# A change to a kernel

A Trainium2 kernel in raw Bass. Each change is traced through the code before it is run; then its result is given, and at the end why.

## The inputs

From the reference program:

~~~python
kernel_name = 'mk_conv_preact_d2_conv_nchw256_r4_df77d2'
~~~

The reference program's inputs, by name, type and shape:

~~~text
x: float32 [8, 64, 16, 16]
L0_conv_in_proj_w: float32 [324, 64]
L0_conv_conv_w: float32 [128, 4]
L0_conv_conv_b: float32 [128]
L0_conv_dt_bias: float32 [4]
L0_conv_A_log: float32 [4]
L0_conv_D: float32 [4]
L0_conv_norm_w: float32 [64]
L0_conv_out_proj_w: float32 [64, 128]
L0_conv_se_w1: float32 [16, 64]
L0_conv_se_b1: float32 [16]
L0_conv_se_w2: float32 [64, 16]
L0_conv_se_b2: float32 [64]
L1_conv_bn1_g: float32 [64]
L1_conv_bn1_b: float32 [64]
L1_conv_bn1_m: float32 [64]
L1_conv_bn1_v: float32 [64]
L1_conv_conv1_w: float32 [64, 64, 3, 3]
L1_conv_bn2_g: float32 [64]
L1_conv_bn2_b: float32 [64]
L1_conv_bn2_m: float32 [64]
L1_conv_bn2_v: float32 [64]
L1_conv_conv2_w: float32 [64, 64, 3, 3]
L1_conv_threshold: float32 [1]
~~~

## The kernel

This version passes the check below. Parts that the changes do not touch are left out, as marked.

~~~python
from contextlib import ExitStack
import numpy as np
import concourse.bass as bass
from concourse import mybir
ALU = mybir.AluOpType
ACT = mybir.ActivationFunctionType
AX = mybir.AxisListType
F32 = mybir.dt.float32
BF16 = mybir.dt.bfloat16
P = 128
BATCH, CH, SIDE = 8, 64, 16
TOK = SIDE * SIDE
HALF_B = BATCH // 2
COLS = HALF_B * TOK
BANK = 512
HEADS, HDIM, NST, TAPS = 4, 16, 32, 4
CHUNK = 64
# ... lines 18 to 28 left out
_z = (1 + np.cos(np.pi * (np.arange(64) + 0.5) / 64)) / 18
_s = np.sqrt(_z)
SERIES = [float(c) for c in np.polyfit(_z, np.arctanh(_s) / _s, 4)]
V_CBX, V_CBB, V_CBC = 4, 9, 14
V_D, V_NW = 15, 16
V_G1, V_B1, V_M1, V_V1 = 17, 18, 19, 20
V_G2, V_B2, V_M2, V_V2 = 21, 22, 23, 24
V_SB1, V_SB2 = 25, 26
V_TH = 27
# ... lines 38 to 45 stand in the diff
A_N = 208
# ... lines 47 to 53 stand in the diff
        def sem(name):
            return ctx.enter_context(nc.semaphore(name))
        x_sb = sb("x_sb", [P, HALF_B, TOK])
        wa_sb = sb("wa_sb", [P, A_N])
        wb_sb = sb("wb_sb", [P, B_N])
        vc = sb("vc", [P, V_N])
        cs = sb("cs", [P, K_N])
        w1n = sb("w1n", [P, W33])
        w1t = sb("w1t", [P, W33])
        w2t = sb("w2t", [P, W33])
        ident = cs[:, K_ID:K_ID + P]
# ... lines 65 to 82 stand in the diff
        csilu = sb("csilu", [P, 2, TOK])
        dtx = sb("dtx", [P, IH])
        dta = sb("dta", [P, IH])
        dtb = sb("dtb", [P, IH])
# ... lines 87 to 98 left out
        after = sb("after", [P, P])
# ... lines 100 to 158 left out
        wmv = sb("wmv", [P, 2, 2])
        aw = sb("aw", [P, 2])
        mxs = sb("mxs", [1, CH])
        mxr = sb("mxr", [1, 1])
# ... lines 163 to 175 stand in the diff
        zero_bf, zero_dam, zero_xdz, zero_conv, zero_eps, masks_ready = (
            sem(n) for n in ("zero_bf", "zero_dam", "zero_xdz", "zero_conv", "zero_eps", "masks_ready"))
        sel_ready, delta_ready = sem("sel_ready"), sem("delta_ready")
        mv_ready, mv_act, msq_ready, gm_ready, var_ready, v0_ready, rstd_ready, nbias_ready, u_dve, u_act = (
            sem(n) for n in ("mv_ready", "mv_act", "msq_ready", "gm_ready", "var_ready", "v0_ready", "rstd_ready", "nbias_ready",
                             "u_dve", "u_act"))
        ones_ready, tap_ready, zero_u = (sem(n) for n in ("ones_ready", "tap_ready", "zero_u"))
        xs_proj, b_proj, c_proj, dt_proj, z_proj, z0_proj, x0_proj = (
            sem(n) for n in ("xs_proj", "b_proj", "c_proj", "dt_proj", "z_proj", "z0_proj", "x0_proj"))
        x_silu, b_silu, c_silu = (sem(n) for n in ("x_silu", "b_silu", "c_silu"))
        a_ready, dt_arg, dt_neg, dt_exp, dt_ready, da_ready, parts_ready = (
            sem(n) for n in ("a_ready", "dt_arg", "dt_neg", "dt_exp", "dt_ready", "da_ready", "parts_ready"))
        row_ready, rows_sb, sums_ready, lx_ready, dl_ready = (
            sem(n) for n in ("row_ready", "rows_sb", "sums_ready", "lx_ready", "dl_ready"))
        spread, scanned = sem("spread"), sem("scanned")
        silu_z, z0_silu, gated0 = sem("silu_z"), sem("z0_silu"), sem("gated0")
        g_half, g_ready, g_sb, m_ready = (sem(n) for n in ("g_half", "g_ready", "g_sb", "m_ready"))
        dt_wide, prefix_sums, lxb_ready, yd_zero, yd_ready, diag_ready = (
            sem(n) for n in ("dt_wide", "prefix_sums", "lxb_ready", "yd_zero", "yd_ready", "diag_ready"))
        xt_ready, bt_ready, bt_sb, xd_ready, x2_ready = (
            sem(n) for n in ("xt_ready", "bt_ready", "bt_sb", "xd_ready", "x2_ready"))
        s_ready, h_ready, yi_ready, ya_ready = (sem(n) for n in ("s_ready", "h_ready", "yi_ready", "ya_ready"))
        yg_ready, ysq_ready, ssq_ready, r0_ready, r2_ready, rq_ready, ygr_ready, yn_ready, o_ready = (
            sem(n) for n in ("yg_ready", "ysq_ready", "ssq_ready", "r0_ready", "r2_ready", "rq_ready", "ygr_ready", "yn_ready",
                             "o_ready"))
        osum_ready, osq_ready, oxs_ready, mom_ready = (
            sem(n) for n in ("osum_ready", "osq_ready", "oxs_ready", "mom_ready"))
        s4_ready, f1_ready, f1_sb, f2_ready, sg_ready, x1_ready = (
            sem(n) for n in ("s4_ready", "f1_ready", "f1_sb", "f2_ready", "sg_ready", "x1_ready"))
        onep_ready, res_ready, relu1, h1_ready, conv1, relu2, h2_ready, conv2, o_done = (
            sem(n) for n in ("onep_ready", "res_ready", "relu1", "h1_ready", "conv1", "relu2", "h2_ready", "conv2", "o_done"))
        a4_ready, aw_ready, mxr_ready, norm_ready, hard_ready, w_mm, w_copy, w_pool, w_act = (sem(n) for n in ("a4_ready", "aw_ready", "mxr_ready", "norm_ready", "hard_ready", "w_mm", "w_copy", "w_pool", "w_act"))
        std_ready, w_norm, w_int, wq_ready, bn_ready, norm_w_ready, abs_sum, act_sum, w_stats, bn1_ready = (
            sem(n) for n in ("std_ready", "w_norm", "w_int", "wq_ready", "bn_ready", "norm_w_ready", "abs_sum", "act_sum", "w_stats", "bn1_ready"))
        block = ctx.enter_context(nc.Block())
        tiles = [(j, b, k) for j in range(2) for b in range(2) for k in range(2)]
        def tile(j, b, k, h=0):
            return 8 * j + 4 * b + 2 * k + h
        def wide(ap, n):
            return ap.unsqueeze(2).broadcast_to([ap.shape[0], ap.shape[1], n])
        @block.sync
        def _(sp):
            sp.dma_start(x_sb[:, 0:2, :], x[:, 0:2, :]).then_inc(ld_x0, 16)
# ... lines 219 to 224 stand in the diff
            sp.dma_start(out[:, ROUNDS[0], :], o_sb[:, ROUNDS[0], :]).then_inc(st_out, 16)
            for m, b in enumerate((1, 3)):
                sp.wait_ge(o_done, m + 2)
                sp.dma_start(out[:, b, :], o_sb[:, b, :]).then_inc(st_out, 16)
            sp.wait_ge(st_out, 48)
        @block.tensor
        def _(pe):
            mul = nc.tensor.matmul
            def pair_stats(bank, col, turn):
# ... lines 234 to 236 left out
                mul(o, pair, mv[:, :, :], start=True, stop=False)
                pe.wait_ge(msq_ready, turn)
                mul(o[:, :, 1], pair, msq[:, :], start=False, stop=True).then_inc(gm_ready, 1)
            def keep_warm(count, bank=WARM):
                for _ in range(count):
                    mul(ps[:, bank, :], zbf[:, 0:P], zbf[:, :], start=True, stop=True)
            pe.wait_ge(zero_bf, 1)
            keep_warm(8)
            pe.wait_ge(ld_x0, 16)
            keep_warm(2)
            pe.wait_ge(ld_vec, 16)
            pair_stats(STAT, 0, 1)
# ... lines 249 to 255 stand in the diff
                    if b == 0:
                        pe.wait_ge(u_dve, j + 1)
                    else:
                        pe.wait_ge(u_act, j + 1)
                    for k in range(2):
                        col = HEADS * tile(j, b, k)
                        at = TAPS - 1 + P * k
                        last = mul(ps[:, DTB, col:col + 8], u[:, 2 * j + b, at:at + P], wa_sb[:, A_DT + 8 * j:A_DT + 8 * j + 8],
                                   start=False, stop=(j, b, k) == (1, 1, 1))
            last.then_inc(dt_proj, 1)
# ... lines 266 to 295 stand in the diff
            by_k = dtp[:, :].rearrange("p (m k e) -> p m k e", k=2, e=8)
            sums = ps[:, DTB, CHUNK:CHUNK + L_N]
            pairs = sums[:, L_2:L_N].rearrange("p (z m e) -> p z m e", z=2, e=8)
            mul(sums[:, L_1:L_1 + IH], after[:, :], dtp[:, :], start=True, stop=True)
            mul(pairs[:, 0], after2[:, :], by_k[:, :, 0, :], start=True, stop=True)
            mul(pairs[:, 1], after2[:, :], by_k[:, :, 0, :], start=True, stop=False)
            mul(pairs[:, 1], half_ones[:, 0:1].broadcast_to([P, P]), by_k[:, :, 1, :], start=False, stop=True).then_inc(sums_ready, 1)
            def prefix(j, *ts):
                for t in ts:
                    at = HEADS * (8 * j + 2 * t)
# ... lines 306 to 313 stand in the diff
                for c2 in range(2):
                    last = mul(ps[half(c2), SPREAD[1], CHUNK * g:CHUNK * g + CHUNK],
# ... lines 316 to 322 stand in the diff
                j, i4 = divmod(g, 4)
                o = ps[:, SPREAD[g % 2], :].rearrange("p (b h t) -> p b h t", b=2, t=CHUNK)
                for head in range(HEADS):
                    e = HEADS * i4 + head
                    for c2 in range(2):
                        last = mul(o[half(c2), :, head, :], hot[half(c2), e:e + 1].broadcast_to([CH, CH]), rows3[half(c2), 2 * j:2 * j + 2, :],
                                   start=True, stop=True, tile_position=(CH * c2, CH * c2))
                last.then_inc(spread, 1)
            def inner_products(p, b):
                s = slice(64 * p + 32 * b, 64 * p + 32 * b + 32)
                for j in range(2):
                    for c in range(4):
                        k, c2 = divmod(c, 2)
                        t = slice(CHUNK * c, CHUNK * c + CHUNK)
                        col = CHUNK * (4 * j + 2 * k + p)
                        last = mul(ps[half(c2), GB[b], col:col + CHUNK], bc[s, j, t], csilu[s, j, t],
                                   start=True, stop=True, tile_position=(s.start, CH * c2))
                last.then_inc(g_half if p == 0 else g_ready, 1)
            def x_to_tokens(j):
                pe.wait_ge(x_silu, j + 1)
                for b in range(2):
                    for k in range(2):
                        col = P * (2 * b + k)
                        last = nc.tensor.transpose(ps[:, XTB[j], col:col + P], xc[:, 2 * j + b, P * k:P * k + P], ident)
                last.then_inc(xt_ready, 1)
            def gate(bank, at, done):
                for h, j, p in halves:
                    last = mul(ps[half(p), bank[j], :], at[half(h), :], u[half(h), 2 * j:2 * j + 2, TAPS - 1:UP], start=True, stop=True,
                               tile_position=(CH * h, CH * p))
                last.then_inc(done, 1)
# ... lines 353 to 359 stand in the diff
            spread_rows(2)
            pe.wait_ge(dt_wide, 2)
# ... lines 362 to 374 stand in the diff
            spread_rows(7)
            for j in range(2):
# ... lines 377 to 383 stand in the diff
            pe.wait_ge(scanned, 8)
            pe.wait_ge(ld_wb, 16)
            gate(SPREAD, wb_sb[:, B_Z0:B_Z0 + CH], z0_proj)
            pe.wait_ge(c_silu, 1)
# ... lines 388 to 393 left out
            gate(SPREAD, wa_sb[:, A_Z:A_Z + CH], z_proj)
            pe.wait_ge(bt_sb, 1)
            pe.wait_ge(w_pool, 2)
            mul(ps[:, STAT, 112:114], half_ones, sc[:, 16:18], start=True, stop=True).then_inc(w_mm, 1)
            pe.wait_ge(x2_ready, 6)
            for j in range(2):
                for q in range(4):
                    p, b = divmod(q, 2)
                    o = ps[32 * q:32 * q + 32, HB, :].rearrange("p (c j e) -> p c j e", j=2, e=CH)[:, :, j, :]
                    for c in (1, 2):
                        mul(o[:, c], bt[:, 2 * j, q, :], x2b[:, c - 1, 2 * j + b, p, :], start=(j == 0 and c == 1), stop=False)
            for j in range(2):
                for q in range(4):
                    p, b = divmod(q, 2)
                    o = ps[32 * q:32 * q + 32, HB, :].rearrange("p (c j e) -> p c j e", j=2, e=CH)[:, :, j, :]
                    for c in (0, 2):
                        k = c // 2
                        last = mul(o[:, c], bt[0:CH, 2 * j + k, q, :], x2a[:, tile(j, b, k, p), :, :], start=False,
                                   stop=(j == 1 and c == 2), tile_position=(0, 32 * q))
            last.then_inc(s_ready, 1)
            def inside(j, b):
                for c2 in range(2):
                    s = half(c2)
                    for k in range(2):
                        for e in range(2):
                            for p in range(2):
                                for pr in range(2):
# ... lines 421 to 423 left out
                                    last = mul(ps[q0:q0 + 32, YA[j][c2], col:col + CHUNK], xdz[s, i, head, :, :], mm[s, i, head, :],
# ... lines 425 to 438 left out
            for j in range(2):
                for p in range(2):
                    for b in range(2):
                        q = 2 * p + b
                        s = slice(32 * q, 32 * q + 32)
                        for c in range(1, 4):
                            col = CHUNK * (4 * j + c)
                            last = mul(ps[half(p), YI[b], col:col + CHUNK], hc[s, c - 1, j, :],
                                       csilu[s, j, CHUNK * c:CHUNK * c + CHUNK], start=True, stop=True, tile_position=(32 * q, 64 * p))
                last.then_inc(yi_ready, 1)
            def gated_share(j):
                for b in range(2):
                    for p in range(2):
                        h = p ^ j
                        at = BANK * j + TOK * b
                        mul(ps[half(h), PO[2 * j + b], 0:TOK], wb_sb[half(p), B_O1:B_O1 + CH], g0[half(p), at:at + TOK],
                            start=True, stop=False, tile_position=(CH * p, CH * h))
            def squares(j):
                pe.wait_ge(ysq_ready, j + 1)
                for p in range(2):
                    last = mul(ps[half(p), SSQ[j], :], cs[half(p), K_HALF + CH * p:K_HALF + CH * p + CH],
                               ysq[half(p), BANK * j:BANK * j + BANK], start=True, stop=True, tile_position=(CH * p, CH * p))
                last.then_inc(ssq_ready, 1)
            def project(j, b):
                pe.wait_ge(yn_ready, 2 * j + b + 1)
                for p in range(2):
                    h = p ^ j
                    at = BANK * j + TOK * b
                    last = mul(ps[half(h), PO[2 * j + b], 0:TOK], wo2[half(p), :], yn[half(p), at:at + TOK],
                               start=False, stop=True, tile_position=(CH * p, CH * h))
                last.then_inc(o_ready, 1)
            def out_sums(j):
                for p in range(2):
# ... lines 472 to 474 left out
                    last = mul(ps[half(h), OSUM[j], 16:18], wo2[half(p), :], ysum[half(p), 2 * j:2 * j + 2],
                               start=False, stop=True, tile_position=(CH * p, CH * h))
                last.then_inc(osum_ready, 1)
# ... lines 478 to 506 left out
            mul(ps[0:32, SE[1], 0:4], wb_sb[:, B_F1:B_F1 + 32], s4[:, :], start=True, stop=True).then_inc(f1_ready, 1)
# ... lines 508 to 511 left out
            mul(ps[:, SE[1], 4:8], wb_sb[0:32, B_F2:B_F2 + P], f1[:, :], start=True, stop=True).then_inc(f2_ready, 1)
            keep_warm(4, CONV[0])
            pe.wait_ge(mom_ready, 4)
            mul(sums2, pair, mom[:, :, :], start=False, stop=True).then_inc(gm_ready, 1)
            keep_warm(16, CONV[0])
            def conv(turn, wk, src):
                for tap in range(9):
                    dy, dx = divmod(tap, 3)
                    for far in range(2):
                        b = turn + 2 * far
                        for row in (0, CH):
                            col = CH - row if far else row
                            last = mul(ps[col:col + CH, CONV[turn] + far, 0:TOK], wk[row:row + CH, tap, :],
                                       src[row:row + CH, b, dy:dy + SIDE, dx:dx + SIDE], start=(tap == 0), stop=(tap == 8),
                                       tile_position=(row, col))
                return last
# ... lines 528 to 532 left out
            for turn in range(2):
                pe.wait_ge(h2_ready, turn + 1)
                conv(turn, wk2, h2).then_inc(conv2, 1)
        @block.scalar
# ... lines 537 to 544 stand in the diff
            act.wait_ge(ld_x1, 16)
            go(wjunk[:, 0:TOK], x_sb[:, 3, :], ACT.Copy, scale=1.0 / TOK, accum_out=mv[:, 3, 0:1]).then_inc(mv_act, 1)
            go(wjunk[:, TOK:2 * TOK], x_sb[:, 3, :], ACT.Square, scale=1.0 / TOK ** 0.5, accum_out=mv[:, 3, 1:2]).then_inc(mv_act, 1)
            act.wait_ge(mv_act, 2)
# ... lines 549 to 555 stand in the diff
            def spread_of(c, w):
                act.wait_ge(act_sum, 3 * c + 1)
                go(wmv[:, c, 0:1], wsum[:, c:c + 1], ACT.Copy, scale=1.0 / W33).then_inc(act_sum, 1)
                go(wsum[:, 2 + c:3 + c], wsum[:, c:c + 1], ACT.Copy, scale=-1.0 / (W33 * W33 ** 0.5)).then_inc(act_sum, 1)
                act.wait_ge(act_sum, 3 * c + 3)
                go(wjunk[:, :], w[:, :], ACT.Square, scale=1.0 / W33 ** 0.5, bias=wsum[:, 2 + c:3 + c],
                   accum_out=wmv[:, c, 1:2]).then_inc(w_stats, 1)
            act.wait_ge(dt_proj, 1)
            go(dta[:, :], ps[:, DTB, 0:IH], ACT.Abs).then_inc(dt_neg, 1)
# ... lines 565 to 573 left out
            def spread_steps(j):
                h = slice(IH // 2 * j, IH // 2 * j + IH // 2)
                go(dtw[:, h, :], wide(dtp[:, h], HDIM), ACT.Copy).then_inc(dt_wide, 1)
# ... lines 577 to 579 left out
            go(lx[:, :], ps[:, DTB, CHUNK:CHUNK + L_N], ACT.Exp, scale=-1.0).then_inc(lx_ready, 1)
            act.wait_ge(w_mm, 1)
            go(sc[:, 0:1], ps[:, STAT, 0:1], ACT.Copy, scale=1.0 / W33)
            go(mxs[:, :], ps[0:1, STAT, 8:8 + CH], ACT.Copy).then_inc(w_copy, 1)
            spread_steps(1)
            def decay(j):
                act.wait_ge(prefix_sums, j + 1)
                go(lxb[:, BANK * j:BANK * j + BANK].rearrange("p (m t) -> p m t", m=2), ps[:, BC[0]:BC[0] + 2, TOK:2 * TOK],
# ... lines 588 to 594 left out
            go(sc[:, 1:2], ps[:, STAT, 80:81], ACT.Copy).then_inc(w_copy, 1)
            decay(1)
            act.wait_ge(b_proj, 1)
            go(bc[:, :, :], ps[:, BC[0]:BC[0] + 2, 0:TOK], ACT.Silu, bias=vc[:, V_CBB:V_CBB + 1]).then_inc(b_silu, 1)
            act.wait_ge(xs_proj, 1)
# ... lines 600 to 609 stand in the diff
            for j in range(2):
                go(sg0[:, BANK * j:BANK * j + BANK], ps[:, SPREAD[j], :], ACT.Silu).then_inc(z0_silu, 1)
            g_by_b = gsb[:, :, :].rearrange("p (j b i) t -> p b j (i t)", j=2, b=2)
            for b in range(2):
# ... lines 614 to 616 left out
            for j in range(2):
                go(sz[:, BANK * j:BANK * j + BANK], ps[:, SPREAD[j], :], ACT.Silu).then_inc(silu_z, 1)
            act.wait_ge(w_mm, 4)
            go(sc[:, 18:20], ps[:, STAT, 112:114], ACT.Copy).then_inc(w_copy, 1)
            act.wait_ge(s_ready, 1)
            go(hc[:, :, :, :].rearrange("p c j e -> p (c j e)"), ps[:, HB, 0:6 * CH], ACT.Copy).then_inc(h_ready, 1)
            go(preload[:, :], vc[:, V_V1:V_V1 + 1], ACT.Abs_reciprocal_sqrt)
# ... lines 624 to 626 left out
            def first_root(j):
                act.wait_ge(ssq_ready, j + 1)
                go(r0[:, BANK * j:BANK * j + BANK], ps[:, SSQ[j], :], ACT.Abs_reciprocal_sqrt, scale=1.0 / CH,
                   bias=epsc[:, :]).then_inc(r0_ready, 1)
# ... lines 631 to 640 left out
            def scaled_weights(c, w, ld):
                act.wait_ge(ld, 16)
                go(w[:, :], w[:, :], ACT.Relu, scale=sc[:, 40 + c:41 + c], bias=sc[:, 44 + c:45 + c]).then_inc(w_norm, 1)
# ... lines 644 to 658 left out
            go(f1[:, :], ps[0:32, SE[1], 0:4], ACT.Relu, scale=1.0 / TOK, bias=vc[0:32, V_SB1:V_SB1 + 1]).then_inc(f1_sb, 1)
# ... lines 660 to 662 left out
            go(sg[:, :], ps[:, SE[1], 4:8], ACT.Sigmoid, bias=vc[:, V_SB2:V_SB2 + 1]).then_inc(sg_ready, 1)
            scaled_weights(1, w2t, ld_w2t)
            act.wait_ge(a4_ready, 2)
            for b in (2, 3):
                go(qa[:, b, :], x1[:, b, :], ACT.Relu, scale=a4[:, b:b + 1], bias=b4[:, b:b + 1]).then_inc(relu1, 1)
            def residual_term(b):
                go(res[:, b, :], x1[:, b, :], ACT.Identity, scale=onep[:, b:b + 1], bias=nbias[:, b:b + 1]).then_inc(res_ready, 1)
            act.wait_ge(onep_ready, 1)
            act.wait_ge(nbias_ready, 2)
# ... lines 672 to 675 left out
            for turn in range(2):
                act.wait_ge(conv1, turn + 1)
                go(qc[:, turn, :], ps[:, CONV[turn], 0:TOK], ACT.Relu, scale=bnp[:, 2:3], bias=bnp[:, 3:4]).then_inc(relu2, 1)
# ... lines 679 to 681 left out
        def _(dve):
# ... lines 683 to 687 left out
            vec_ = nc.vector
            ts, tt, stt = vec_.tensor_scalar, vec_.tensor_tensor, vec_.scalar_tensor_tensor
            def channel_stats(turn):
                for b in range(3):
                    last = vec_.bn_aggr(mv[:, b, :], st[:, b, :])
                last.then_inc(mv_ready, 1)
                dve.wait_ge(mv_ready, turn)
                tt(msq[:, 0:3], mv[:, 0:3, 0], mv[:, 0:3, 0], ALU.mult).then_inc(msq_ready, 1)
            def group_stats(bank, col, turn):
                g = ps[:, bank, col:col + 2 * HALF_B].rearrange("p (b e) -> p b e", e=2)
                dve.wait_ge(gm_ready, turn)
                seal(vec_.tensor_copy(gmean[:, :], g[:, :, 0]))
                seal(stt(gvar[:, :], gmean[:, :], -1.0, gmean[:, :], ALU.mult, ALU.mult))
                stt(gvar[:, :], g[:, :, 1], EPS, gvar[:, :], ALU.add, ALU.add).then_inc(var_ready, 1)
# ... lines 702 to 710 stand in the diff
                    last = vec_.bn_stats(st[:, b, :], x_sb[:, b, :])
            seal(last)
            channel_stats(1)
            group_stats(STAT, 0, 1)
            dve.wait_ge(var_ready, 1)
            dve.wait_ge(v0_ready, 1)
            seal(stt(vt[:, :], gvar[:, :], -0.5, v0[:, :], ALU.mult, ALU.mult))
            seal(tt(vt[:, :], vt[:, :], v0[:, :], ALU.mult))
# ... lines 719 to 731 stand in the diff
            ts(dtx[:, :], ps[:, DTB, 0:IH], 0.0, None, ALU.max).then_inc(dt_arg, 1)
            dve.wait_ge(dt_exp, 1)
            seal(ts(dtz[:, :], dtb[:, :], 2.0, None, ALU.add))
            seal(vec_.reciprocal(dtz[:, :], dtz[:, :]))
            seal(tt(dta[:, :], dtb[:, :], dtz[:, :], ALU.mult))
            seal(tt(dtz[:, :], dta[:, :], dta[:, :], ALU.mult))
            seal(ts(dtp[:, :], dtz[:, :], SERIES[0], None, ALU.mult))
            for c in SERIES[1:-1]:
                seal(stt(dtp[:, :], dtp[:, :], c, dtz[:, :], ALU.add, ALU.mult))
            seal(stt(dtp[:, :], dtp[:, :], SERIES[-1], dta[:, :], ALU.add, ALU.mult))
            seal(stt(dt[:, :], dtp[:, :], 2.0, dtx[:, :], ALU.mult, ALU.add))
            dve.wait_ge(a_ready, 1)
            tt(dtp[:, :].rearrange("p (i h) -> p i h", h=HEADS), dt[:, :].rearrange("p (i h) -> p i h", h=HEADS),
               aexp[:, :].unsqueeze(1).broadcast_to([P, TILES, HEADS]), ALU.mult).then_inc(dt_ready, 1)
# ... lines 746 to 750 left out
            seal(vec_.tensor_copy(damp[:, :, 0, :], d))
            seal(tt(r3, d, damp[:, :, 0, :], ALU.subtract))
            seal(vec_.tensor_copy(damp[:, :, 1, :], r3))
            tt(damp[:, :, 2, :], r3, damp[:, :, 1, :], ALU.subtract).then_inc(parts_ready, 1)
            dve.wait_ge(row_ready, 1)
            vec_.tensor_copy(rows3[:, :, :], ps[0:SELK, SPREAD[1], 0:256].rearrange("p (g t) -> p g t", t=CHUNK)).then_inc(rows_sb, 1)
            dve.wait_ge(w_copy, 1)
            vec_.tensor_reduce(mxr[:, :], mxs[:, :], AX.X, ALU.max).then_inc(mxr_ready, 1)
            def products(g):
                dve.wait_ge(spread, g + 1)
                dst = ell[:, g // 4, g % 4, :, :, :].rearrange("p b h t -> p (b h t)")
                vec_.tensor_tensor_scan(dst, ps[:, SPREAD[g % 2], :], delta[:, :], 0.0, ALU.mult, ALU.add).then_inc(scanned, 1)
# ... lines 763 to 766 left out
            tt(sc[:, 8:9], sc[:, 2:3], vc[:, V_TH:V_TH + 1], ALU.is_gt).then_inc(hard_ready, 1)
# ... lines 768 to 776 left out
            def dt_x(j):
                dve.wait_ge(xt_ready, j + 1)
                src = ps[:, XTB[j], :].rearrange("p (i r e d) -> p i r e d", r=2, e=2, d=HDIM)
                for e in range(2):
                    i8 = slice(8 * j, 8 * j + 8)
                    tt(xdz_v[:, i8, :, e, e, :], src[:, :, :, e, :],
                       dt_v[:, i8, :, e].unsqueeze(3).broadcast_to([P, 8, 2, HDIM]), ALU.mult).then_inc(xd_ready, 1)
            def x_to_end(j):
# ... lines 785 to 788 left out
                for z in range(2):
                    tt(x2b[:, z, 2 * j:2 * j + 2, :, :].rearrange("p b h (e d) -> p b (h e) d", d=HDIM), x_t[:, :, 0],
                       dl23[:, z, 2 * j:2 * j + 2, :].unsqueeze(3).broadcast_to([P, 2, 8, HDIM]), ALU.mult).then_inc(x2_ready, 1)
# ... lines 792 to 796 left out
            def blocks(j, b):
                i4 = slice(8 * j + 4 * b, 8 * j + 4 * b + 4)
                g = gsb[:, i4, :].unsqueeze(2).broadcast_to([P, 4, HEADS, CHUNK])
                tt(mm[:, i4, :, :], ell[:, j, :, b, :, :], g, ALU.mult).then_inc(m_ready, 1)
            def decayed(j):
                at = slice(BANK * j, BANK * j + BANK)
                later = lambda ap: ap.rearrange("p (b t) -> p b t", b=2)[:, :, CHUNK:TOK]
                dve.wait_ge(yi_ready, 2)
                tt(later(yd[:, at]), ps[:, YI[0]:YI[0] + 2, TOK * j + CHUNK:TOK * j + TOK], later(lxb[:, at]), ALU.mult).then_inc(yd_ready, 1)
            def gated_y(j):
                at = slice(BANK * j, BANK * j + BANK)
# ... lines 808 to 814 left out
                tt(yg[:, at], y1[:, at], sz[:, at], ALU.mult).then_inc(yg_ready, 1)
# ... lines 816 to 818 left out
            def integer_weights(w, wk):
                ts(wk[:, :, :].rearrange("p a c -> p (a c)"), w[:, :], MAGIC, LEVELS / 2, ALU.subtract, ALU.subtract).then_inc(wq_ready, 1)
            def gate_product(b):
                at = slice(TOK * b, TOK * b + TOK)
# ... lines 823 to 826 left out
            def times_root(j):
                at = slice(BANK * j, BANK * j + BANK)
                dve.wait_ge(r0_ready, j + 1)
                tt(ygr[:, at], yg[:, at], r0[:, at], ALU.mult).then_inc(ygr_ready, 1)
            def root_error(j):
                at = slice(BANK * j, BANK * j + BANK)
                dve.wait_ge(r2_ready, j + 1)
                stt(rq[:, at], ps[:, SSQ[j], :], CH * EPS, r2[:, at], ALU.add, ALU.mult).then_inc(rq_ready, 1)
            def normalize(j, b):
                at = slice(BANK * j + TOK * b, BANK * j + TOK * b + TOK)
# ... lines 837 to 875 left out
            vec_.tensor_copy(s4[:, :].rearrange("p (j b) -> p j b", j=2), ps[:, OSUM[0]:OSUM[1] + 1:OSUM[1] - OSUM[0], 16:18]).then_inc(s4_ready, 1)
# ... lines 877 to 879 left out
            def residual(b):
                stt(x1[:, b, :], ps[:, PO[b], 0:TOK], sg[:, b:b + 1], x_sb[:, b, :],
                    ALU.mult, ALU.add).then_inc(x1_ready, 1)
            dve.wait_ge(s4_ready, 1)
            ts(mo[:, :, 0], s4[:, :], 1.0 / TOK, None, ALU.mult).then_inc(mom_ready, 1)
# ... lines 885 to 888 left out
            stt(mo[:, :, 1], oxs[:, :], 2.0 / TOK, mt[:, :], ALU.mult, ALU.add).then_inc(mom_ready, 1)
            dve.wait_ge(mom_ready, 3)
            tt(mom[:, :, :], mo[:, :, :], sg[:, :].unsqueeze(2).broadcast_to([P, HALF_B, 2]), ALU.mult).then_inc(mom_ready, 1)
# ... lines 892 to 897 left out
            ts(a4[:, :], rstd[:, :], bnp[:, 0:1], None, ALU.mult).then_inc(a4_ready, 1)
            dve.wait_ge(nbias_ready, 2)
            ts(b4[:, :], nbias[:, :], bnp[:, 0:1], bnp[:, 1:2], ALU.mult, ALU.add).then_inc(a4_ready, 1)
# ... lines 901 to 907 left out
            def round_off(bs):
                ts(h1[:, bs, 1:1 + SIDE, 1:1 + SIDE], qb[:, bs, :].rearrange("p b (y x) -> p b y x", x=SIDE), MAGIC, MAGIC,
                   ALU.add, ALU.subtract).then_inc(h1_ready, 1)
            bn_affine(0)
            seal(bn_affine(1))
            for turn, bs in enumerate(ROUNDS):
# ... lines 914 to 916 left out
                if turn == 0:
                    ts(onep[:, :], rstd[:, :], 1.0, None, ALU.add).then_inc(onep_ready, 1)
# ... lines 919 to 921 left out
            for turn, bs in enumerate(ROUNDS):
# ... lines 923 to 926 left out
                ts(h2[:, bs, 1:1 + SIDE, 1:1 + SIDE], qb[:, bs, :].rearrange("p b (y x) -> p b y x", x=SIDE), MAGIC, MAGIC,
                   ALU.add, ALU.subtract).then_inc(h2_ready, 1)
            dve.wait_ge(res_ready, 2)
            dve.wait_ge(conv2, 1)
            stt(o_sb[:, ROUNDS[0], :], ps[:, CONV[0]:CONV[0] + 2, 0:TOK], 2.0 / (LEVELS * LEVELS), res[:, ROUNDS[0], :],
                ALU.mult, ALU.add).then_inc(o_done, 1)
            dve.wait_ge(res_ready, 4)
            dve.wait_ge(conv2, 2)
            for far in range(2):
                stt(o_sb[:, 1 + 2 * far, :], ps[:, CONV[1] + far, 0:TOK], 2.0 / (LEVELS * LEVELS), res[:, 1 + 2 * far, :],
                    ALU.mult, ALU.add).then_inc(o_done, 1)
        @block.gpsimd
        def _(pool):
# ... lines 940 to 953 left out
            pool.wait_ge(yd_zero, 1)
            gp.memset(epsc[:, :], EPS).then_inc(zero_eps, 1)
            pool.wait_ge(zero_eps, 1)
# ... lines 957 to 962 stand in the diff
            gp.affine_select(after2[:, :], onesq[:, :], [[-1, P]], ALU.is_gt, 0.0, base=0, channel_multiplier=1).then_inc(masks_ready, 1)
            pool.wait_ge(masks_ready, 1)
            gp.tensor_scalar(rsel[:, :], cs[:, K_ROW:K_ROW + CHUNK], 1.0, 0.0, ALU.mult, ALU.add).then_inc(sel_ready, 1)
            pool.wait_ge(sel_ready, 1)
            gp.tensor_scalar(hot[:, :], cs[0:SELK, K_SEL:K_SEL + GRP], 1.0, 0.0, ALU.mult, ALU.add).then_inc(sel_ready, 1)
# ... lines 968 to 971 left out
            seal(gp.tensor_scalar(bnp[:, 4:5], vc[:, V_V1:V_V1 + 1], EPS, None, ALU.add))
            seal(gp.tensor_scalar(bnp[:, 5:6], vc[:, V_V2:V_V2 + 1], EPS, None, ALU.add))
            seal(gp.tensor_tensor(bnp[:, 4:6], bnp[:, 4:6], mhalf[:, 0:2], ALU.pow))
            seal(gp.tensor_tensor(bnp[:, 4:5], bnp[:, 4:5], vc[:, V_G1:V_G1 + 1], ALU.mult))
            seal(gp.tensor_tensor(bnp[:, 5:6], bnp[:, 5:6], vc[:, V_G2:V_G2 + 1], ALU.mult))
            seal(gp.tensor_tensor(bnp[:, 6:7], bnp[:, 4:5], vc[:, V_M1:V_M1 + 1], ALU.mult))
            seal(gp.tensor_tensor(bnp[:, 7:8], bnp[:, 5:6], vc[:, V_M2:V_M2 + 1], ALU.mult))
            seal(gp.tensor_tensor(bnp[:, 6:7], vc[:, V_B1:V_B1 + 1], bnp[:, 6:7], ALU.subtract))
            seal(gp.tensor_tensor(bnp[:, 7:8], vc[:, V_B2:V_B2 + 1], bnp[:, 7:8], ALU.subtract))
# ... lines 981 to 983 left out
            gp.tensor_scalar(delta[:, :].rearrange("p (e t) -> p e t", t=CHUNK),
                             cs[:, K_DELTA:K_DELTA + CHUNK].unsqueeze(1).broadcast_to([P, 8, CHUNK]),
                             1.0, 0.0, ALU.mult, ALU.add).then_inc(delta_ready, 1)
            pool.wait_ge(delta_ready, 1)
            gp.tensor_scalar(diag_d[:, :], ident, vc[:, V_D:V_D + 1], None, ALU.mult).then_inc(diag_ready, 1)
            pool.wait_ge(diag_ready, 1)
            pool.wait_ge(ld_wb, 16)
            gp.tensor_scalar(wo2[:, :], wb_sb[:, B_O2:B_O2 + CH], vc[:, V_NW:V_NW + 1], -0.5 / CH, ALU.mult, ALU.mult).then_inc(norm_w_ready, 1)
# ... lines 992 to 996 left out
            gp.tensor_tensor(sc[:, 24:25], vc[:, V_TH:V_TH + 1], sc[:, 2:3], ALU.subtract).then_inc(norm_ready, 1)
# ... lines 998 to 1015 left out
            seal(gp.tensor_scalar(sc[:, 38:40], sc[:, 38:40], 1e-6, None, ALU.add))
# ... lines 1017 to 1019 left out
            gp.tensor_scalar(sc[:, 44:46], sc[:, 44:46], 1.0, LEVELS / 2, ALU.add, ALU.mult).then_inc(std_ready, 1)
# ... lines 1021 to 1023 left out
            seal(gp.tensor_tensor(sc[:, 27:28], sc[:, 27:28], sc[:, 26:27], ALU.add))
# ... lines 1025 to 1030 left out
            gp.tensor_tensor(rstd[:, :], gvar[:, :], mhalf[:, :], ALU.pow).then_inc(rstd_ready, 1)
def constants():
    c = np.zeros((P, K_N), np.float32)
    r = np.arange(P)
    c[:, K_ID:K_ID + P] = np.eye(P)
    c[:, K_HALF:K_HALF + P] = r[:, None] // 64 == r[None] // 64
    c[:, K_HALF + P:K_HALF + P + CH] = r[:, None] < 64
# ... lines 1038 to 1046 stand in the diff
    o[0, :, 0] = w
    o[1, :, 1] = w
    return o.reshape(2 * k, 2 * n)
def kernel(x, L0_conv_in_proj_w, L0_conv_conv_w, L0_conv_conv_b, L0_conv_dt_bias, L0_conv_A_log, L0_conv_D, L0_conv_norm_w,
# ... lines 1051 to 1055 left out
    f = np.float32
    wt = np.asarray(L0_conv_in_proj_w).T
    wa = np.zeros((P, A_N), f)
    ot = np.asarray(L0_conv_out_proj_w).T
    wb = np.zeros((P, B_N), f)
    for h in range(2):
        s = slice(64 * h, 64 * h + 64)
        wa[s, A_XS:A_XS + 64] = wt[:, 192:256]
        wa[s, A_B:A_B + 32] = wt[:, 256:288]
        wa[s, A_C:A_C + 32] = wt[:, 288:320]
        wa[s, A_Z:A_Z + 64] = wt[:, 128:192]
        for j in range(2):
            at = A_DT + 8 * j + 4 * (h ^ j)
            wa[s, at:at + 4] = wt[:, 320:324]
        wb[s, B_Z0:B_Z0 + 64] = wt[:, 0:64]
        wb[s, B_X0:B_X0 + 64] = wt[:, 64:128]
        wb[s, B_O1:B_O1 + 64] = ot[0:64]
        wb[s, B_O2:B_O2 + 64] = ot[64:128]
    wb[:, B_F1:B_F1 + 32] = twice(np.asarray(L0_conv_se_w1).T)
    wb[0:32, B_F2:B_F2 + P] = twice(np.asarray(L0_conv_se_w2).T)
    vec = np.zeros((P, V_N), f)
    cw, cb = np.asarray(L0_conv_conv_w), np.asarray(L0_conv_conv_b)
    for col, s, rep in ((V_CBX, slice(0, 64), 2), (V_CBB, slice(64, 96), 4), (V_CBC, slice(96, 128), 4)):
        vec[:, col] = np.tile(cb[s], rep)
    vec[:, V_D] = np.tile(np.repeat(np.asarray(L0_conv_D), HDIM), 2)
    for col, a in ((V_NW, L0_conv_norm_w), (V_G1, L1_conv_bn1_g), (V_B1, L1_conv_bn1_b), (V_M1, L1_conv_bn1_m),
                   (V_V1, L1_conv_bn1_v), (V_G2, L1_conv_bn2_g), (V_B2, L1_conv_bn2_b), (V_M2, L1_conv_bn2_m),
                   (V_V2, L1_conv_bn2_v), (V_SB2, L0_conv_se_b2)):
        vec[:, col] = np.tile(np.asarray(a), 2)
    vec[0:32, V_SB1] = np.tile(np.asarray(L0_conv_se_b1), 2)
    vec[:, V_TH] = np.asarray(L1_conv_threshold)[0]
    vec[:, V_DTB:V_DTB + HEADS] = np.asarray(L0_conv_dt_bias)
    vec[:, V_ALOG:V_ALOG + HEADS] = np.asarray(L0_conv_A_log)
    r = np.arange(P)
    vec[:, V_PAIR:V_PAIR + P] = 0.5 * (r[:, None] // 2 == r[None] // 2)
# ... lines 1091 to 1097 stand in the diff
    }
    arrays = {k: np.ascontiguousarray(a) for k, a in arrays.items()}
    nc = bacc.Bacc("TRN2", target_bir_lowering=False, num_devices=1)
    args = [nc.dram_tensor(k, a.shape, F32, kind="ExternalInput").ap() for k, a in arrays.items()]
    out = nc.dram_tensor("out", (P, HALF_B, TOK), F32, kind="ExternalOutput").ap()
    build(nc, *args, out)
    ran = run_bass_kernel_spmd(nc, [arrays], core_ids=[0])
    return ran.results[0]["out"].reshape(2, CH, HALF_B, TOK).transpose(0, 2, 1, 3).reshape(BATCH, CH, SIDE, SIDE)
~~~

## The check

Each version is built for the chip and then run in the instruction-level simulator with its race detector on. The run must end, and the outputs must be finite and agree with the reference within bounds. A version can fail by a data race, a semaphore race, a deadlock, NaN or inf, wrong values, a read of memory that it has not written, or a refusal by the build. The simulator fills memory that was never written with NaN and refuses most reads of bytes that still belong to an earlier tile. The race detector takes semaphore waits and drains, with what follows from them, as order. Queue order serves between TensorE's matmuls and transposes, except in the row-tile case below; on another engine it does not order a compute instruction's write after an earlier compute instruction's read, whatever the distance. It also counts as data races, when nothing orders them, two engines on one PSUM bank and 32-partition quadrant, reads included; two matmuls from different row tiles of one tiling mode into one bank and quadrant; and two Pool instructions in which different Q7 cores both read or both write the same 16 partitions, the cores being counted from each operand's start partition. A wait on an engine's compute instruction covers its earlier compute instructions. Most reads of SBUF or PSUM bytes last written under another tensor's name are refused, padding included.

## Change 1, to the kernel above

~~~diff
--- before.py
+++ after.py
@@ -38,8 +38,8 @@
 V_DTB, V_ALOG = 28, 32
 V_PAIR = 36
 V_N = 36 + P
-K_ID, K_HALF, K_ROW, K_DELTA, K_SEL = 0, 128, 320, 384, 448
-K_N = 480
+K_ID, K_HALF, K_ROW, K_DELTA, K_SEL, K_DUP = 0, 128, 320, 384, 448, 480
+K_N = 608
 L_1, L_2, L_3, L_N = 0, 64, 96, 128
 A_XS, A_B, A_C, A_Z, A_DT = 0, 64, 96, 128, 192
 A_TAP = 128
@@ -47,7 +47,8 @@
 B_Z0, B_X0, B_O1, B_O2, B_F1, B_F2 = 0, 64, 128, 192, 256, 288
 B_N = 416
 UP = TAPS - 1 + TOK
-def build(nc, x, wa, cw, wb, vec, cst, c1n, c1t, c2t, out):
+TP = TAPS - 2 + TOK
+def build(nc, x, xt, wa, cw, wb, vec, cst, c1n, c1t, c2t, out):
     with ExitStack() as ctx:
         def sb(name, shape, dt=F32):
             return ctx.enter_context(nc.sbuf_tensor(name, shape, dt))
@@ -65,18 +66,21 @@
         pair = vc[:, V_PAIR:V_PAIR + P]
         half_ones = cs[:, K_HALF:K_HALF + P]
         one_row = cs[0:1, K_HALF:K_HALF + CH]
-        cw_sb = sb("cw_sb", [P, TAPS * A_TAP])
-        wtap = sb("wtap", [P, TAPS, A_TAP])
+        cw_sb = sb("cw_sb", [P, 2 * A_TAP])
+        wtap = sb("wtap", [P, 2, A_TAP])
+        xt_sb = sb("xt_sb", [P, 2, HALF_B, TOK])
+        ut = sb("ut", [P, 2, HALF_B, TP])
+        rw = sb("rw", [P, 2, 2, HALF_B])
+        rn = sb("rn", [P, 2, HALF_B])
+        rstd, nbias = rn[:, 0, :], rn[:, 1, :]
         u = sb("u", [P, HALF_B, UP])
         st = sb("st", [P, HALF_B, 6])
         mv = sb("mv", [P, HALF_B, 2])
         msq = sb("msq", [P, HALF_B])
         gmean = sb("gmean", [P, HALF_B])
         gvar = sb("gvar", [P, HALF_B])
-        rstd = sb("rstd", [P, HALF_B])
         v0 = sb("v0", [P, HALF_B])
         vt = sb("vt", [P, HALF_B])
-        nbias = sb("nbias", [P, HALF_B])
         mhalf = sb("mhalf", [P, HALF_B])
         xc = sb("xc", [P, HALF_B, TOK])
         bc = sb("bc", [P, 2, TOK])
@@ -163,13 +167,15 @@
         sc = sb("sc", [P, 64])
         bnp = sb("bnp", [P, 8])
         ps = ctx.enter_context(nc.psum_tensor("ps", [P, 8, BANK], F32))
-        XS, BC, DTB, STAT, WARM = (0, 1), (2, 3), 4, 7, 6
+        XS, BC, DTB, STAT, WARM, RWB = (0, 1), (2, 3), 4, 7, 6, (5, 6)
         SPREAD, GB, ZB, XTB, BTB = (5, 6), (2, 3), (2, 3), (0, 1), 4
         HB, YI, YA, SSQ, PO = 4, (5, 6), ((0, 1), (2, 3)), (0, 1), (4, 7, 5, 6)
         X0B, SE, OSUM, CONV = (4, 7), (0, 1), (2, 3), (2, 5)
         ROUNDS = (slice(0, 4, 2), slice(1, 4, 2))
         ld_x0, ld_x1, ld_wa, ld_cw, ld_vec, ld_cst, ld_wb = (
             sem(n) for n in ("ld_x0", "ld_x1", "ld_wa", "ld_cw", "ld_vec", "ld_cst", "ld_wb"))
+        ld_xt0, ld_xt1, rw_wide, rw_ready, ut_dve, ut_pool, ut_ready = (
+            sem(n) for n in ("ld_xt0", "ld_xt1", "rw_wide", "rw_ready", "ut_dve", "ut_pool", "ut_ready"))
         ld_w1n, ld_w1t, ld_w2t = (sem(n) for n in ("ld_w1n", "ld_w1t", "ld_w2t"))
         st_out = sem("st_out")
         dve_step, pool_step = sem("dve_step"), sem("pool_step")
@@ -219,6 +225,7 @@
             sp.dma_start(vc[:, :], vec).then_inc(ld_vec, 16)
             sp.dma_start(wa_sb[:, :], wa).then_inc(ld_wa, 16)
             sp.dma_start(cw_sb[:, :], cw).then_inc(ld_cw, 16)
+            sp.dma_start(xt_sb[:, 0, :, :], xt[:, 0, :, :]).then_inc(ld_xt0, 16)
             sp.dma_start(w2t[:, :], c2t).then_inc(ld_w2t, 16)
             sp.dma_start(w1t[:, :], c1t).then_inc(ld_w1t, 16)
             sp.wait_ge(o_done, 1)
@@ -249,7 +256,14 @@
             pe.wait_ge(ones_ready, 1)
             mul(ps[:, DTB, 0:IH].rearrange("p (i h) -> p i h", h=HEADS), onesq[0:1, :],
                 vc[0:1, V_DTB:V_DTB + HEADS].unsqueeze(1).broadcast_to([1, TILES, HEADS]), start=True, stop=False)
-            keep_warm(5)
+            keep_warm(6)
+            pe.wait_ge(ld_cst, 16)
+            pe.wait_ge(nbias_ready, 1)
+            for h in range(2):
+                s = slice(CH * h, CH * h + CH)
+                last = mul(ps[:, RWB[h], 0:8], cs[s, K_DUP:K_DUP + P], rn[s, :, :].rearrange("p e b -> p (e b)"),
+                           start=True, stop=True, tile_position=(CH * h, 0))
+            last.then_inc(rw_wide, 1)
             pe.wait_ge(ld_wa, 16)
             for j in range(2):
                 for b in range(2):
@@ -266,30 +280,31 @@
             halves = [(h, j, h ^ j) for h in range(2) for j in range(2)]
             def half(p):
                 return slice(CH * p, CH * p + CH)
-            pe.wait_ge(zero_u, 1)
-            pe.wait_ge(tap_ready, 1)
-            def state_projection(at, bank_col, taps=range(TAPS)):
-                for k in taps:
+            def state_projection(at):
+                for m in range(2):
                     for h, j, p in halves:
                         for b in range(2):
                             q = 32 * (2 * p + b)
-                            last = mul(ps[q:q + 32, BC[j], bank_col:bank_col + TOK], wtap[half(h), k, at:at + 32],
-                                       u[half(h), 2 * j + b, k:k + TOK], start=(k == 0), stop=(k == TAPS - 1),
-                                       tile_position=(CH * h, q))
+                            last = mul(ps[q:q + 32, BC[j], TOK * (at == A_C):TOK * (at == A_C) + TOK], wtap[:, m, at:at + 32],
+                                       ut[:, h, 2 * j + b, 2 * m:2 * m + TOK], start=(m == 0), stop=(m == 1), tile_position=(0, q))
                 return last
-            def x_projection(k):
-                for h, j, p in halves:
-                    last = mul(ps[half(p), XS[j], :], wtap[half(h), k, A_XS:A_XS + CH], u[half(h), 2 * j:2 * j + 2, k:k + TOK],
-                               start=(k == 0), stop=(k == TAPS - 1), tile_position=(CH * h, CH * p))
-                return last
-            state_projection(A_B, 0).then_inc(b_proj, 1)
+            pe.wait_ge(tap_ready, 1)
+            pe.wait_ge(ut_ready, 1)
+            pe.wait_ge(ut_dve, 2)
+            for h, j, p in halves:
+                if 2 * h + j:
+                    pe.wait_ge(ut_pool, 4 * h + 2 * j)
+                for m in range(2):
+                    last = mul(ps[half(p), XS[j], :], wtap[:, m, A_XS:A_XS + CH], ut[:, h, 2 * j:2 * j + 2, 2 * m:2 * m + TOK],
+                               start=(m == 0), stop=(m == 1), tile_position=(0, CH * p))
+            last.then_inc(xs_proj, 1)
+            state_projection(A_B).then_inc(b_proj, 1)
             pe.wait_ge(var_ready, 1)
             pe.wait_ge(aw_ready, 1)
             pe.wait_ge(abs_sum, 1)
             pe.wait_ge(ld_cst, 16)
             nc.tensor.transpose(ps[0:1, STAT, 8:8 + CH], aw[0:CH, 1:2], ident[0:CH, 0:CH])
             mul(ps[:, STAT, 0:1], pair, aw[:, 0:1], start=True, stop=True).then_inc(w_mm, 1)
-            x_projection(0)
             pe.wait_ge(dt_arg, 1)
             pe.wait_ge(masks_ready, 1)
             pe.wait_ge(dt_ready, 1)
@@ -306,8 +321,6 @@
                     last = mul(ps[:, BC[t // 2], TOK + P * (t % 2):TOK + P * (t % 2) + P], dtw[:, at:at + 8, :].rearrange("p i d -> p (i d)"), upto[:, :],
                                start=True, stop=True)
                 return last
-            pe.wait_ge(dt_wide, 1)
-            prefix(0, 0, 1)
             pe.wait_ge(parts_ready, 1)
             pe.wait_ge(sel_ready, 2)
             for g in range(GROUPS):
@@ -316,7 +329,8 @@
                                damp[half(c2), g, :, :].rearrange("p a e -> p (a e)"), rsel[half(c2), :], start=True, stop=True,
                                tile_position=(CH * c2, CH * c2))
             last.then_inc(row_ready, 1)
-            prefix(0, 2, 3).then_inc(prefix_sums, 1)
+            pe.wait_ge(dt_wide, 1)
+            prefix(0, 0, 1, 2, 3).then_inc(prefix_sums, 1)
             def spread_rows(g):
                 if g >= 2:
                     pe.wait_ge(scanned, g - 1)
@@ -353,7 +367,6 @@
             pe.wait_ge(rows_sb, 1)
             spread_rows(0)
             spread_rows(1)
-            x_projection(1)
             pe.wait_ge(mxr_ready, 1)
             mul(ps[0:CH, STAT, 80:81], one_row, mxr[:, :], start=True, stop=True)
             mul(ps[CH:P, STAT, 80:81], one_row, mxr[:, :], start=True, stop=True).then_inc(w_mm, 1)
@@ -362,13 +375,11 @@
             pe.wait_ge(lxb_ready, 1)
             prefix(1, 0, 1, 2, 3).then_inc(prefix_sums, 1)
             spread_rows(3)
-            x_projection(2)
             spread_rows(4)
-            x_projection(3).then_inc(xs_proj, 1)
             spread_rows(5)
             pe.wait_ge(lxb_ready, 2)
             pe.wait_ge(b_silu, 1)
-            state_projection(A_C, TOK, range(0, 2))
+            state_projection(A_C).then_inc(c_proj, 1)
             spread_rows(6)
             x_to_tokens(0)
             x_to_tokens(1)
@@ -377,7 +388,6 @@
                 for k in range(2):
                     last = nc.tensor.transpose(ps[:, BTB, P * (2 * j + k):P * (2 * j + k) + P], bc[:, j, P * k:P * k + P], ident)
             last.then_inc(bt_ready, 1)
-            state_projection(A_C, TOK, range(2, TAPS)).then_inc(c_proj, 1)
             pe.wait_ge(w_pool, 1)
             pe.wait_ge(w_stats, 2)
             mul(ps[:, STAT, 96:99], half_ones, sc[:, 8:11], start=True, stop=True).then_inc(w_mm, 1)
@@ -537,8 +547,9 @@
         def _(act):
             go = nc.scalar.activation
             act.dma_start(x_sb[:, 2:4, :], x[:, 2:4, :]).then_inc(ld_x1, 16)
+            act.dma_start(cs[:, :], cst).then_inc(ld_cst, 16)
+            act.dma_start(xt_sb[:, 1, :, :], xt[:, 1, :, :]).then_inc(ld_xt1, 16)
             act.dma_start(w1n[:, :], c1n).then_inc(ld_w1n, 16)
-            act.dma_start(cs[:, :], cst).then_inc(ld_cst, 16)
             act.dma_start(wb_sb[:, :], wb).then_inc(ld_wb, 16)
             act.wait_ge(ld_vec, 16)
             go(preload[:, :], vc[:, V_V1:V_V1 + 1], ACT.Abs_reciprocal_sqrt)
@@ -549,7 +560,6 @@
             act.wait_ge(var_ready, 1)
             go(v0[:, :], gvar[:, :], ACT.Abs_reciprocal_sqrt).then_inc(v0_ready, 1)
             act.wait_ge(nbias_ready, 1)
-            act.wait_ge(zero_u, 1)
             for b in (1, 3):
                 go(u[:, b, TAPS - 1:UP], x_sb[:, b, :], ACT.Identity, scale=rstd[:, b:b + 1], bias=nbias[:, b:b + 1]).then_inc(u_act, 1)
             go(aexp[:, :], vc[:, V_ALOG:V_ALOG + HEADS], ACT.Exp).then_inc(a_ready, 1)
@@ -600,10 +610,10 @@
             for j in range(2):
                 go(xc[:, 2 * j:2 * j + 2, :], ps[:, XS[j], :].rearrange("p (b t) -> p b t", b=2), ACT.Silu,
                    bias=vc[:, V_CBX:V_CBX + 1]).then_inc(x_silu, 1)
+            act.wait_ge(c_proj, 1)
+            go(csilu[:, :, :], ps[:, BC[0]:BC[0] + 2, TOK:2 * TOK], ACT.Silu, bias=vc[:, V_CBC:V_CBC + 1]).then_inc(c_silu, 1)
             act.wait_ge(bt_ready, 1)
             go(bt[:, :, :, :].rearrange("p c q n -> p (c q n)"), ps[:, BTB, :], ACT.Copy).then_inc(bt_sb, 1)
-            act.wait_ge(c_proj, 1)
-            go(csilu[:, :, :], ps[:, BC[0]:BC[0] + 2, TOK:2 * TOK], ACT.Silu, bias=vc[:, V_CBC:V_CBC + 1]).then_inc(c_silu, 1)
             act.wait_ge(w_mm, 3)
             go(sc[:, 12:15], ps[:, STAT, 96:99], ACT.Copy).then_inc(w_copy, 1)
             act.wait_ge(z0_proj, 1)
@@ -702,9 +712,9 @@
             def negative_bias(turn):
                 dve.wait_ge(rstd_ready, turn)
                 stt(nbias[:, :], gmean[:, :], -1.0, rstd[:, :], ALU.mult, ALU.mult).then_inc(nbias_ready, 1)
-            vec_.memset(u[:, :, 0:TAPS - 1], 0.0).then_inc(zero_u, 1)
             vec_.memset(zbf[:, :], 0.0).then_inc(zero_bf, 1)
             vec_.memset(msq[:, 3:4], 0.0)
+            vec_.memset(ut[:, :, :, 0:2], 0.0).then_inc(zero_u, 1)
             for m, ld in enumerate((ld_x0, ld_x1)):
                 dve.wait_ge(ld, 16)
                 for b in ((0, 1), (2,))[m]:
@@ -719,13 +729,22 @@
             stt(rstd[:, :], vt[:, :], 1.5, v0[:, :], ALU.add, ALU.mult).then_inc(rstd_ready, 1)
             negative_bias(1)
             dve.wait_ge(nbias_ready, 1)
-            dve.wait_ge(zero_u, 1)
             for b in (0, 2):
                 ts(u[:, b, TAPS - 1:UP], x_sb[:, b, :], rstd[:, b:b + 1], nbias[:, b:b + 1], ALU.mult, ALU.add).then_inc(u_dve, 1)
+            dve.wait_ge(rw_wide, 1)
+            vec_.tensor_copy(rw[:, :, :, :].rearrange("p h e b -> p h (e b)"), ps[:, RWB[0]:RWB[1] + 1, 0:8]).then_inc(rw_ready, 1)
+            dve.wait_ge(rw_ready, 1)
+            dve.wait_ge(ld_xt0, 16)
+            dve.wait_ge(zero_u, 1)
+            for b in range(2):
+                ts(ut[:, 0, b, 2:TP], xt_sb[:, 0, b, :], rw[:, 0, 0, b:b + 1], rw[:, 0, 1, b:b + 1], ALU.mult, ALU.add).then_inc(ut_dve, 1)
             dve.wait_ge(ld_wa, 16)
             dve.wait_ge(ld_cw, 16)
-            tt(wtap[:, :, :], cw_sb[:, :].rearrange("p (k c) -> p k c", k=TAPS),
-               wa_sb[:, 0:A_TAP].unsqueeze(1).broadcast_to([P, TAPS, A_TAP]), ALU.mult).then_inc(tap_ready, 1)
+            tt(wtap[:, :, :], cw_sb[:, :].rearrange("p (k c) -> p k c", k=2),
+               wa_sb[:, 0:A_TAP].unsqueeze(1).broadcast_to([P, 2, A_TAP]), ALU.mult).then_inc(tap_ready, 1)
+            dve.wait_ge(ut_dve, 2)
+            dve.wait_ge(ut_pool, 6)
+            vec_.memset(ut[0:CH, :, :, 2:3], 0.0).then_inc(ut_ready, 1)
             dve.wait_ge(ld_w1n, 16)
             vec_.tensor_reduce(aw[:, 1:2], w1n[:, :], AX.X, ALU.max, apply_absolute_value=True).then_inc(aw_ready, 1)
             dve.wait_ge(dt_neg, 1)
@@ -957,6 +976,14 @@
             gp.memset(h1[:, :, :, :], 0.0)
             gp.memset(h2[:, :, :, :], 0.0).then_inc(zero_conv, 1)
             pool.wait_ge(zero_conv, 1)
+            pool.wait_ge(rw_ready, 1)
+            pool.wait_ge(zero_u, 1)
+            pool.wait_ge(ld_xt0, 16)
+            pool.wait_ge(ld_xt1, 16)
+            for h, b in ((0, 2), (0, 3), (1, 0), (1, 1), (1, 2), (1, 3)):
+                gp.tensor_scalar(ut[:, h, b, 2:TP], xt_sb[:, h, b, :], rw[:, h, 0, b:b + 1], rw[:, h, 1, b:b + 1],
+                                 ALU.mult, ALU.add).then_inc(ut_pool, 1)
+            pool.wait_ge(ut_pool, 6)
             pool.wait_ge(ld_cst, 16)
             gp.affine_select(upto[:, :], half_ones, [[1, P]], ALU.is_ge, 0.0, base=0, channel_multiplier=-1)
             gp.affine_select(after[:, :], half_ones, [[-1, P]], ALU.is_gt, 0.0, base=0, channel_multiplier=1)
@@ -1038,9 +1065,16 @@
     t = np.arange(CHUNK)
     c[:, K_ROW:K_ROW + CHUNK] = (r[:, None] % 64 == t) & (t > 0)
     c[:, K_DELTA:K_DELTA + CHUNK] = r[:, None] % 64 == t
+    c[:, K_DUP:K_DUP + P] = r[:, None] % 64 == r[None] % 64
     k = np.arange(SELK)
     c[0:SELK, K_SEL:K_SEL + GRP] = (k[:, None] % GRP == np.arange(GRP)) & (k[:, None] % CH < PARTS * GRP)
     return c
+def tap_pairs(x):
+    x = x.reshape(2, HALF_B, CH, TOK).transpose(2, 0, 1, 3)
+    o = np.zeros((2, CH, 2, HALF_B, TOK), np.float32)
+    o[0, :, :, :, 1:] = x[:, :, :, :-1]
+    o[1] = x
+    return o.reshape(P, 2, HALF_B, TOK)
 def twice(w):
     k, n = w.shape
     o = np.zeros((2, k, 2, n), w.dtype)
@@ -1091,7 +1125,8 @@
     w1, w2 = np.asarray(L1_conv_conv1_w), np.asarray(L1_conv_conv2_w)
     arrays = {
         "x_in": np.asarray(x).reshape(2, HALF_B, CH, TOK).transpose(0, 2, 1, 3).reshape(P, HALF_B, TOK),
-        "wa_in": wa, "cw_in": np.tile(cw.T.reshape(1, TAPS * A_TAP), (P, 1)), "wb_in": wb, "vec_in": vec, "cst_in": constants(),
+        "xt_in": tap_pairs(np.asarray(x)), "wa_in": wa,
+        "cw_in": np.repeat(cw.T.reshape(2, 2, A_TAP).transpose(1, 0, 2), CH, axis=0).reshape(P, 2 * A_TAP), "wb_in": wb, "vec_in": vec, "cst_in": constants(),
         "c1n_in": np.tile(w1.reshape(CH, W33), (2, 1)),
         "c1t_in": np.tile(w1.transpose(1, 2, 3, 0).reshape(CH, W33), (2, 1)),
         "c2t_in": np.tile(w2.transpose(1, 2, 3, 0).reshape(CH, W33), (2, 1)),
~~~

### Trace

**Step 1. Hunks in order.**
- Constants: `K_DUP = 480`, `K_N = 608`, `TP = 258`, and `build` gains `xt`.
- Tensors: `cw_sb` and `wtap` go from four taps to two; new `xt_sb`, `ut`, `rw`, `rn`; `rstd` and `nbias` become views of `rn`.
- PSUM: `RWB = (5, 6)`. Seven semaphores are added.
- SP queue: load of `xt` half 0.
- PE start: `keep_warm(6)`, then two matmuls into banks 5 and 6 with `rw_wide`.
- PE projections: two K=128 taps on `ut`; x whole and early, B next, C later in one piece; `prefix(0, ...)` in one call after the row matmuls.
- ACT: DMA order, one `zero_u` wait removed, `c_silu` moved before the `bt` copy.
- DVE: the memset of `u` is replaced by one of `ut`; new `rw` copy, two `ut` images, a column memset.
- Pool: six `ut` images before the masks.
- Host: `K_DUP`, `tap_pairs`, new `cw_in`, `xt_in`.

**Step 2. Host layout.** `tap_pairs` gives [64, h, b, t] in each half; the lower half holds x[t-1], the upper x[t]. `ut` column c therefore holds x[c-3] below and x[c-2] above. At column 2m+t these are taps 2m and 2m+1 of a four-tap causal filter. `cw.T.reshape(2, 2, A_TAP).transpose(1, 0, 2)` is [half, m, c], and `np.repeat(..., CH, axis=0)` gives taps 0, 2 below and 1, 3 above. `wa` is equal in both halves. The last slice is 2:258 and TP is 258, so it is in bounds. The dictionary order x, xt, wa, cw, wb, vec, cst matches `build`.

**Step 3. Padding.** For t=0, m=0 both halves need zeros: columns 0 and 1 come from `memset(ut[:, :, :, 0:2], 0.0)`. For m=1, t=0 the lower half needs column 2 zero (x[-1]). The image writes the bias there, and `memset(ut[0:CH, :, :, 2:3], 0.0)` replaces it. Is that overwrite ordered? DVE waits `ut_dve` 2 and `ut_pool` 6 first, which covers all eight images (2+6). Every byte of `ut` is written.

**Step 4. Broadcast of statistics.** `rn` holds rstd in 0:4 and nbias in 4:8. `nbias_ready` 1 follows `rstd_ready` 1 on DVE, so the PE reads both complete. For h=1, `cs[64:128, K_DUP:]` is [64, 128] with ones where k%64 equals m%64, so output row m is `rn[64 + m%64]`. The operands start at partition 64, agreeing with row position 64; the output starts at 0. Each output is 8 fp32 columns in one bank. The PE waits `ld_cst`. Views `rstd[:, b:b+1]` slice an AP, as `ident` already does.

**Step 5. Do row tiles meet in a bank?** h=0 writes bank 5 and h=1 bank 6, so these two do not. Bank 6 also takes `keep_warm`, with 128 rows; that is another tiling mode, and in queue order. The later row matmuls into `SPREAD[1]` (bank 6) use 64x64 tiles after `parts_ready`, which DVE posts long after its copy from banks 5 and 6. Bank 5 is next written by `spread_rows(0)`, after `rows_sb`, also later on DVE. The PE work between uses banks 4, 0 to 3 and 7. No conflict with the DVE read.

**Step 6. Image writers.** DVE: copy into `rw`, wait `rw_ready`, `ld_xt0`, `zero_u`, then b=0, 1. Pool: waits `rw_ready` and both loads, then (0,2), (0,3), (1,0) to (1,3). Scalars are [P, 1] fp32 in SBUF, and Pool has no PSUM operand because `rw` is in SBUF. All Pool operands start at partition 0, so each core keeps its own 16 partitions.

**Step 7. x projection.** Turns: (0,0,0) bank 0 lower; (0,1,1) bank 1 upper; (1,0,1) bank 0 upper; (1,1,0) bank 1 lower. `ut_pool` waits are 2, 4, 6, matching the Pool order; `ut_ready` already implies 6. Each output is 2x256=512 columns, one bank. The Trainium skill's PSUM page gives a starting matmul's clear the bank and the written quadrants; here each bank-half has its own m=0, m=1 pair, closed before the next.

**Step 8. B and C projections.** m is outermost. Can an m=0 clear another open group? The eight (j, q) pairs are distinct bank-quadrants: two banks by q = 32(2p+b), each q once per j. So no. B fills columns 0:256. `prefix(0)` then writes 256:512 with start=True, after B closed; the clear affects bits, not data. C follows `lxb_ready` 2 and `b_silu` 1, so ACT has finished with both column halves of banks 2 and 3.

**Step 9. ACT move of `c_silu`.** ACT order is now `b_silu`, `x_silu` 1 and 2, wait `c_proj`, `c_silu`, wait `bt_ready`. `c_proj` on the PE needs `lxb_ready` 2 and `b_silu`, both earlier on ACT. After it the PE writes banks 5, 6, 0, 1, 4, 7 until `wait_ge(c_silu, 1)`. No printed write hits 2 or 3 during the ACT read. Early XS data in banks 0 and 1 is next overwritten by `x_to_tokens(j)`, which waits `x_silu` j+1.

**Step 10. Removed waits.** The PE's and ACT's `zero_u` waits served `u[:, :, 0:3]`. The printed readers of `u` (dt projection and `gate`) begin at `TAPS - 1`. Lines 388-393 and 478-506 are left out. For `ut`, the PE's `ut_ready` wait covers the zeroing memset, earlier on DVE.

**Step 11. Cycles?** Pool waits `rw_ready`; that needs DVE, which needs `rw_wide`, which needs `nbias_ready`, `ld_cst` and the PE's earlier `ones_ready`. The setter of `ones_ready` is not printed; `after2` reads `onesq` directly after the changed Pool block, and that block does not write it, so its data comes from earlier or elsewhere. Of the waits the change adds, DVE waits on Pool only at `ut_pool` 6, after `rw_ready` and `tap_ready`. The PE's `masks_ready` and `sel_ready` waits come after the x and B projections. `prefix(0)` waits `dt_wide`, an ACT step; ACT's `decay` waits `prefix_sums` later. No circle.

**Step 12. Second turn.** Pool's `rstd` pow and the second `nbias` rewrite `rn`. The gvar they use comes through `gm_ready` 2, posted by the PE after its `rn` read. The `rw` copy keeps the first-turn values. New semaphores are fed by one engine or one DMA each.

**Step 13. Space.** Growth is 8192+8256+512 plus small tensors, minus 2048: about 15 KB per partition. The total cannot be formed from the printed lines.

**Step 14. Weighing.** No fault was met. The riskiest access is the PE read of column 2 of `ut`, which Pool and then DVE write; `dve.wait_ge(ut_pool, 6)` followed by `ut_ready` closes it. What remains is the unseen lines and the unformed space total. The forecast is a pass.

Verdict before the run: it passes the check (chance of passing: 84 in 100).

### Result

The version passed the check.

## Why change 1 passed

A near version failed with a data race:

~~~text
PsumBankConflict: PSUM bank conflict (core 0): PE WRITE(ps) and the earlier PE WRITE(ps) both use PSUM bank 6, partitions 0-31, and nothing orders them: the earlier instruction is PE instruction #20 and engine PE is only synchronized with PE instructions through #12. PSUM collision: two Tensor Engine matmuls from different row tiles (stationary operands at SBUF partitions 0 and 64, tiling mode 64x128) write the same PSUM bank quadrant (partitions 0-127 and 0-127) without ordering. The PE array runs different row tiles of one tiling mode concurrently; on trn2 this is NRT error 1004 (PSUM_COLLISION) at 4 or more fp32 columns per matmul and silently wrong sums at 1-2 columns.
[cut]
~~~

From that version to this one:

~~~diff
--- before.py
+++ after.py
@@ -168,5 +168,5 @@
         bnp = sb("bnp", [P, 8])
         ps = ctx.enter_context(nc.psum_tensor("ps", [P, 8, BANK], F32))
-        XS, BC, DTB, STAT, WARM = (0, 1), (2, 3), 4, 7, 6
+        XS, BC, DTB, STAT, WARM, RWB = (0, 1), (2, 3), 4, 7, 6, (5, 6)
         SPREAD, GB, ZB, XTB, BTB = (5, 6), (2, 3), (2, 3), (0, 1), 4
         HB, YI, YA, SSQ, PO = 4, (5, 6), ((0, 1), (2, 3)), (0, 1), (4, 7, 5, 6)
@@ -262,5 +262,5 @@
             for h in range(2):
                 s = slice(CH * h, CH * h + CH)
-                last = mul(ps[:, WARM, 8 * h:8 * h + 8], cs[s, K_DUP:K_DUP + P], rn[s, :, :].rearrange("p e b -> p (e b)"),
+                last = mul(ps[:, RWB[h], 0:8], cs[s, K_DUP:K_DUP + P], rn[s, :, :].rearrange("p e b -> p (e b)"),
                            start=True, stop=True, tile_position=(CH * h, 0))
             last.then_inc(rw_wide, 1)
@@ -733,5 +733,5 @@
                 ts(u[:, b, TAPS - 1:UP], x_sb[:, b, :], rstd[:, b:b + 1], nbias[:, b:b + 1], ALU.mult, ALU.add).then_inc(u_dve, 1)
             dve.wait_ge(rw_wide, 1)
-            vec_.tensor_copy(rw[:, :, :, :].rearrange("p h e b -> p (h e b)"), ps[:, WARM, 0:16]).then_inc(rw_ready, 1)
+            vec_.tensor_copy(rw[:, :, :, :].rearrange("p h e b -> p h (e b)"), ps[:, RWB[0]:RWB[1] + 1, 0:8]).then_inc(rw_ready, 1)
             dve.wait_ge(rw_ready, 1)
             dve.wait_ge(ld_xt0, 16)
~~~

The place that could most easily break is the two-matmul broadcast of `rn`. `tile_position=(CH * h, 0)` gives it row tiles 0 and 64, and each writes `ps[:, RWB[h], 0:8]`, all 128 partitions. No wait separates the two.

What keeps it right is `RWB = (5, 6)`: h=0 writes bank 5, h=1 bank 6. The copy follows with `ps[:, RWB[0]:RWB[1] + 1, 0:8]`.

The near version wrote `ps[:, WARM, 8 * h:8 * h + 8]`, both results in bank 6, in columns 0:8 and 8:16. Its message names stationary operands at partitions 0 and 64, mode 64x128 and bank 6, and only these two matmuls were moved by the diff that removed the fault, so they are the pair; only `#20` has an id, beside the PE's synchronized point `#12`.

The rule stands in the message and on the Trainium skill's PSUM page: different row tiles of one tiling mode may not write one bank and quadrant unordered. Disjoint columns do not help.

`keep_warm(6)` also writes bank 6, but over all 128 rows, another tiling mode. The row matmuls in `SPREAD[1]` put each row tile in its own `half(c2)`, so in other quadrants.

On a chip. No chip run of this version is shown, and a pass in the simulator leaves that open.

The trace in hindsight. The forecast was right. Step 5 decided it: it asked whether row tiles meet in a bank and closed that with h=0 in bank 5, h=1 in bank 6, the very difference from the near version. Step 14 instead ranked column 2 of `ut` as riskiest.

Step 3 is loose, though not wrong in its result, in one place: "For t=0, m=0 both halves need zeros: columns 0 and 1". At t=0, m=0 only column 0 is read; column 1 is read at t=1. The memset covers both.

Step 2 is false where it says "`wa` is equal in both halves": the columns from `A_DT` on are placed by `4 * (h ^ j)` and differ. The taps read only `wa_sb[:, 0:A_TAP]`, where the halves are equal, so nothing followed from it.

Steps 11, 12 and 13 leaned on left-out lines: the setter of `ones_ready`, the second statistics turn, and the space total. The pass settles that the kernel fits and does not deadlock in the check.

To carry over. When a change splits a small matmul into row tiles that write the same partitions, check that each row tile has its own PSUM bank or that a wait or an explicit drain orders them; disjoint columns of one bank do not separate them.
